# Placement and block size of the per-tile weights held in the shared PSUM bank, and the one-hot helpers that read them

A Trainium2 kernel in Tile, reviewed for correctness before it was run.

## The reference

~~~python
import numpy as np
import jax
import jax.numpy as jnp
def _softmax(x, axis=-1):
    return jax.nn.softmax(x, axis=axis)
def _gelu(x):
    return jax.nn.gelu(x, approximate=True)
def _silu(x):
    return jax.nn.silu(x)
def _sigmoid(x):
    return jax.nn.sigmoid(x)
def _layernorm(x, axis=-1, eps=1e-05):
    m = jnp.mean(x, axis=axis, keepdims=True)
    v = jnp.var(x, axis=axis, keepdims=True)
    return (x - m) / jnp.sqrt(v + eps)
def _scatter_add(tgt, idx, src, axis=0):
    return tgt.at[idx].add(src)
def _segment_sum(src, seg, n):
    return jax.ops.segment_sum(src, seg, n)
kernel_name = 'mk_gnn_resnorm_d1_gnn_r8_859a8e'
def setup_inputs(seed: int=0):
    np.random.seed(seed)
    _w = jnp.asarray
    def _rec_inputs():
        import jax
        import jax.numpy as jnp
        _gk = jax.random.key(seed)
        x = -0.0003713 + 1 * jax.random.normal(jax.random.fold_in(_gk, 1), (12500, 128), jnp.float32)
        src = jax.random.randint(jax.random.fold_in(_gk, 2), (200000,), 0, 12500, jnp.int32)
        dst = jax.random.randint(jax.random.fold_in(_gk, 3), (200000,), 0, 12500, jnp.int32)
        _o = jnp.argsort(dst, stable=True)
        src = src[_o]
        dst = dst[_o]
        edge_type_8 = jax.random.randint(jax.random.fold_in(_gk, 12), (200000,), 0, 8, jnp.int32)
        return (x, src, dst, edge_type_8)
    x, src, dst, edge_type_8 = _rec_inputs()
    def _L0_gnn_setup():
        import jax, jax.numpy as jnp
        import numpy as np
        N_NODES = 12500
        N_EDGES = 200000
        HIDDEN = 128
        N_REL = 8
        N_BASES = 8
        N_LAYERS = 2
        def _rgcn_conv(x, src, dst, et, basis, comp, root, bias):
            W = jnp.einsum('rb,bio->rio', comp, basis)
            xw = jnp.einsum('ni,rio->nro', x, W)
            msgs = xw[src, et]
            seg = dst * N_REL + et
            summed = jax.ops.segment_sum(msgs, seg, num_segments=N_NODES * N_REL)
            cnt = jax.ops.segment_sum(jnp.ones((msgs.shape[0],), x.dtype), seg, num_segments=N_NODES * N_REL)
            mean = summed / jnp.maximum(cnt, 1.0)[:, None]
            agg = mean.reshape(N_NODES, N_REL, HIDDEN).sum(axis=1)
            return agg + x @ root + bias
        key = jax.random.key(seed)
        ks = jax.random.split(key, 8)
        x = jax.random.normal(ks[0], (N_NODES, HIDDEN), dtype=jnp.float32)
        edge_index = jax.random.randint(ks[1], (2, N_EDGES), 0, N_NODES, dtype=jnp.int64)
        edge_type = jax.random.randint(ks[2], (N_EDGES,), 0, N_REL, dtype=jnp.int64)
        s = 1.0 / np.sqrt(HIDDEN)
        basis = jax.random.normal(ks[3], (N_LAYERS, N_BASES, HIDDEN, HIDDEN), dtype=jnp.float32) * s
        comp = jax.random.normal(ks[4], (N_LAYERS, N_REL, N_BASES), dtype=jnp.float32) * (1.0 / np.sqrt(N_BASES))
        root = jax.random.normal(ks[5], (N_LAYERS, HIDDEN, HIDDEN), dtype=jnp.float32) * s
        bias = jnp.zeros((N_LAYERS, HIDDEN), dtype=jnp.float32)
        return {'x': x, 'edge_index': edge_index, 'edge_type': edge_type, 'basis': basis, 'comp': comp, 'root': root, 'bias': bias}
    _L0_gnn_all = _L0_gnn_setup()
    _L0_gnn_in = {k: v for k, v in _L0_gnn_all.items() if k in ('basis', 'comp', 'root', 'bias')}
    del _L0_gnn_all
    return {'x': x, 'src': src, 'dst': dst, 'edge_type_8': edge_type_8, 'L0_gnn_basis': _L0_gnn_in['basis'], 'L0_gnn_comp': _L0_gnn_in['comp'], 'L0_gnn_root': _L0_gnn_in['root'], 'L0_gnn_bias': _L0_gnn_in['bias']}
def reference(x, src, dst, edge_type_8, L0_gnn_basis, L0_gnn_comp, L0_gnn_root, L0_gnn_bias):
    import jax
    import jax.numpy as jnp
    def _L0_gnn_ref(x, edge_index, edge_type, basis, comp, root, bias):
        import jax, jax.numpy as jnp
        import numpy as np
        N_NODES = 12500
        N_EDGES = 200000
        HIDDEN = 128
        N_REL = 8
        N_BASES = 8
        N_LAYERS = 2
        def _rgcn_conv(x, src, dst, et, basis, comp, root, bias):
            W = jnp.einsum('rb,bio->rio', comp, basis)
            xw = jnp.einsum('ni,rio->nro', x, W)
            msgs = xw[src, et]
            seg = dst * N_REL + et
            summed = jax.ops.segment_sum(msgs, seg, num_segments=N_NODES * N_REL)
            cnt = jax.ops.segment_sum(jnp.ones((msgs.shape[0],), x.dtype), seg, num_segments=N_NODES * N_REL)
            mean = summed / jnp.maximum(cnt, 1.0)[:, None]
            agg = mean.reshape(N_NODES, N_REL, HIDDEN).sum(axis=1)
            return agg + x @ root + bias
        src, dst = (edge_index[0], edge_index[1])
        h = x
        for l in range(N_LAYERS):
            h_new = _rgcn_conv(h, src, dst, edge_type, basis[l], comp[l], root[l], bias[l])
            h_new = jax.nn.relu(h_new)
            h = h_new + h
        return h
    edge_index = jnp.stack([src, dst])
    x = _layernorm(x + _L0_gnn_ref(x, edge_index, edge_type_8, L0_gnn_basis, L0_gnn_comp, L0_gnn_root, L0_gnn_bias), axis=-1)
    return x
_drawn_inputs = setup_inputs
def setup_inputs(seed=0):
    import zlib
    import numpy as np
    out = dict(_drawn_inputs(seed))
    spreads = {'L0_gnn_bias': (0.0, 0.1)}
    factors = {}
    for name, (base, spread) in spreads.items():
        noise = np.random.default_rng([zlib.crc32(name.encode()), seed]).standard_normal(out[name].shape)
        drawn = base * np.exp(spread * noise) if base else spread * noise
        out[name] = jnp.asarray(drawn.astype(out[name].dtype))
    for name, factor in factors.items():
        out[name] = (out[name] * factor).astype(out[name].dtype)
    return out
~~~

## The kernel before

This version failed with a data race:

~~~text
RaceCondition: Single-core race (core 0)
READ(cols_135) without proper synchronization with prior op WRITE(cols_135) which is DVE instruction #157, but this READ is only synchronized with DVE instructions through #156.
Prior Instruction I-884 : DVE TensorCopy wait:S[s_PE]>=28 out=[dt.float32@cols_135_set+434:[[512, 128], [1, 64]]] in=[dt.float32@w_73_set:[[1664, 128], [1, 64]]] 
Current Instruction I-885 : DVE TensorTensor out=[dt.float16@arena_85_set+6183:[[38144, 128], [224, 4], [1, 137]]] in=[dt.float16@cols_135_set+295:[[1024, 128], [176, 4], [1, 137]], dt.float16@arena_85_set+15152:[[38144, 128], [224, 4], [1, 137]]] op=AluOpType.is_equal 
~~~

Parts that the change does not touch are left out, as marked.

~~~python
from contextlib import ExitStack
import concourse.bass as bass
import concourse.tile as tile
from concourse import mybir
from concourse.masks import make_identity
from concourse._compat import with_exitstack
F32 = mybir.dt.float32
F16 = mybir.dt.float16
I32 = mybir.dt.int32
U8 = mybir.dt.uint8
BF16 = mybir.dt.bfloat16
AF = mybir.ActivationFunctionType
ALU = mybir.AluOpType
AX = mybir.AxisListType
PSUM = bass.MemoryType.PSUM
DRAM = bass.MemoryType.DRAM
P_MAX = 128
@with_exitstack
def general_path(
    ctx: ExitStack,
    tc: tile.TileContext,
    x: bass.AP,
# ... lines 23 to 30 left out
):
    nc = tc.nc
    P = 128
    N, D = x.shape
    E = src.shape[0]
    L, NB = basis.shape[0], basis.shape[1]
    R = comp.shape[1]
    NT = (N + P - 1) // P
    G = 4
    NACC = 2
    T = -(-E // (P * G)) * G
    NG = T // G
    FULL = E // T
    TAIL = E - FULL * T
    ROWS = NT * P * R
    SPARE = N * R + R
    assert SPARE + P <= ROWS and D == P and FULL == P - 1 and R * NT <= 1024
    const = ctx.enter_context(tc.tile_pool(name="g_const", bufs=1))
    dram = ctx.enter_context(tc.tile_pool(name="g_dram", bufs=1, space=DRAM))
    src_i = const.tile([P, T], I32, name="src_i")
    key_f = const.tile([P, T], F32, name="key_f")
    lo_h = const.tile([P, T], F16, name="lo_h")
    hk_f = const.tile([P, T], F32, name="hk_f")
    pad0 = 96
    with tc.tile_pool(name="g_edges", bufs=1) as ep:
        dst_i = ep.tile([P, T], I32, name="dst_i")
        et_i = ep.tile([P, T], I32, name="et_i")
# ... lines 58 to 62 left out
        ia = ep.tile([P, T], I32, name="ia")
        fa = ep.tile([P, T], F32, name="fa")
        etf = ep.tile([P, T], F32, name="etf")
# ... lines 66 to 70 left out
        ib = ep.tile([P, T], I32, name="ib")
        fb = ep.tile([P, T], F32, name="fb")
# ... lines 73 to 75 left out
    ident = const.tile([P, P], F32, name="ident")
    make_identity(nc, ident)
    jmp = const.tile([P, P], I32, name="jmp")
    nc.gpsimd.iota(jmp, pattern=[[1, P]], base=0, channel_multiplier=-1)
    earlier = const.tile([P, P], F32, name="earlier")
    nc.vector.tensor_scalar(earlier, jmp, 0.0, None, op0=ALU.is_lt)
    lo_io = const.tile([P, P], F16, name="lo_io")
    nc.gpsimd.iota(lo_io, pattern=[[1, P]], base=0, channel_multiplier=0,
                   allow_small_or_imprecise_dtypes=True)
    hk_io = const.tile([P, NT * R], F16, name="hk_io")
    nc.gpsimd.iota(hk_io, pattern=[[1, NT * R]], base=0, channel_multiplier=0,
                   allow_small_or_imprecise_dtypes=True)
    spare = const.tile([P, 1], F32, name="spare")
    nc.gpsimd.iota(spare, pattern=[[0, 1]], base=SPARE, channel_multiplier=1,
                   allow_small_or_imprecise_dtypes=True)
    eps = const.tile([P, 1], F32, name="eps")
    nc.vector.memset(eps, 1e-5)
    FREE = ROWS * D // P
    ZC = FREE // 14
    accs = [[dram.tile([ROWS, D], F32, name=f"acc{l}_{i}") for i in range(NACC)] for l in range(L)]
    h1_d = dram.tile([N, D], F32, name="h1_d")
# ... lines 97 to 101 left out
    w_sb = const.tile([P, L, R + 1, D], F32, name="w_sb")
    bias_sb = const.tile([P, L, D], F32, name="bias_sb")
    x_sb = const.tile([P, NT, D], F32, name="x_sb")
    h1_sb = const.tile([P, NT, D], F32, name="h1_sb")
    inv = const.tile([P, NT * R], F32, name="inv")
    idx = const.tile([P, T], I32, name="idx")
    def weights():
        with tc.tile_pool(name="g_wload", bufs=1) as wp:
            comp_sb = wp.tile([P, L * R * NB], F32, name="comp_sb")
# ... lines 111 to 114 left out
            for l in range(L):
                b_sb = wp.tile([P, NB, D], F32, name="b_sb")
# ... lines 117 to 126 left out
        NF = N // P
# ... lines 128 to 132 left out
    def edges(l, table, cnt):
        AHEAD = 3
        with ExitStack() as es:
            gp = es.enter_context(tc.tile_pool(name=f"g_gp{l}", bufs=AHEAD + 2))
            wk = es.enter_context(tc.tile_pool(name=f"g_wk{l}", bufs=2))
            pk_p = es.enter_context(tc.tile_pool(name=f"g_pk{l}", bufs=3, space=PSUM))
            pa_p = es.enter_context(tc.tile_pool(name=f"g_pa{l}", bufs=3, space=PSUM))
            rows = {}
            def gather(g):
                rows[g] = gp.tile([P, G, D], F32, name="rows")
                for j in range(G):
                    t = g * G + j
                    nc.gpsimd.indirect_dma_start(
                        out=rows[g][:, j, :], out_offset=None, in_=table,
                        in_offset=bass.IndirectOffsetOnAxis(ap=src_i[:, t:t + 1], axis=0))
            for g in range(min(AHEAD, NG)):
                gather(g)
            for g in range(NG):
                ts = slice(g * G, (g + 1) * G)
                pk = pk_p.tile([P, G, P], F32, name="pk")
# ... lines 153 to 155 left out
                same = wk.tile([P, G, P], F32, name="same", bufs=3)
                nc.vector.tensor_tensor(same, pk, key_f[:, ts].unsqueeze(2).to_broadcast([P, G, P]),
                                        op=ALU.is_equal)
                if l == 0:
                    dup = wk.tile([P, G, P], F32, name="dup")
                    nc.vector.tensor_tensor(dup, same, earlier[:, None, :].to_broadcast([P, G, P]),
                                            op=ALU.mult)
                    n_dup = wk.tile([P, G], F32, name="n_dup")
                    nc.vector.tensor_reduce(n_dup, dup, axis=AX.X, op=ALU.max)
                    off = wk.tile([P, G], F32, name="off")
# ... lines 166 to 168 left out
                    lo1 = wk.tile([P, G, P], F16, name="lo1")
# ... lines 170 to 172 left out
                    hk1 = wk.tile([P, G, NT * R], F16, name="hk1")
# ... lines 174 to 183 left out
                pa = pa_p.tile([P, G, D], F32, name="pa")
                for j in range(G):
                    nc.tensor.matmul(pa[:, j, :], same[:, j, :], xg[:, j, :], start=True, stop=True)
                sums = gp.tile([P, G, D], F32, name="sums")
# ... lines 188 to 196 left out
    def nodes(l, h_sb):
        last = l == L - 1
        with ExitStack() as es:
            sp = es.enter_context(tc.tile_pool(name=f"g_sp{l}", bufs=2))
            wk = es.enter_context(tc.tile_pool(name=f"g_nw{l}", bufs=2))
            pt_p = es.enter_context(tc.tile_pool(name=f"g_pt{l}", bufs=2, space=PSUM))
            po_p = es.enter_context(tc.tile_pool(name=f"g_po{l}", bufs=2, space=PSUM))
            for nt in range(NT):
                n0 = nt * P
                n = min(P, N - n0)
                s = []
                for i in range(NACC):
                    si = sp.tile([P, R * D], F32, name=f"s{i}")
# ... lines 210 to 212 left out
                diag = wk.tile([P, R, P], F32, name="diag")
# ... lines 214 to 216 left out
                mT = wk.tile([P, R + 1, P], F32, name="mT")
                for r0 in range(0, R + 1, 4):
                    r1 = min(r0 + 4, R + 1)
                    pt = pt_p.tile([P, 4, P], F32, name=f"pt{r0}", bufs=2)
                    for r in range(r0, r1):
# ... lines 222 to 228 left out
                po = po_p.tile([P, D], F32, name="po")
                for r in range(R + 1):
                    nc.tensor.matmul(po[:n], mT[:, r, :n], w_sb[:, l, r, :], start=(r == 0), stop=(r == R))
                y = wk.tile([P, D], F32, name="y")
                nc.vector.tensor_add(y[:n], po[:n], bias_sb[:n, l, :])
                h_new = wk.tile([P, D], F32, name="h_new") if last else h1_sb[:, nt, :]
# ... lines 235 to 239 left out
                v = wk.tile([P, D], F32, name="v")
                nc.vector.tensor_add(v[:n], h_new[:n], x_sb[:n, nt, :])
                st = wk.tile([P, nc.vector.BN_STATS_DIM], F32, name="st")
                nc.vector.bn_stats(st[:n], v[:n])
                mv = wk.tile([P, nc.vector.BN_AGGR_DIM], F32, name="mv")
                nc.vector.bn_aggr(mv[:n], st[:n])
                rs = wk.tile([P, 1], F32, name="rs")
                nc.scalar.activation(rs[:n], mv[:n, 1:2], AF.Sqrt, bias=eps[:n])
                nc.vector.reciprocal(rs[:n], rs[:n])
                o = wk.tile([P, D], F32, name="o")
                nc.vector.tensor_scalar(o[:n], v[:n], mv[:n, 0:1], rs[:n], op0=ALU.subtract, op1=ALU.mult)
                nc.scalar.dma_start(out[n0:n0 + n, :], o[:n])
    with tc.tile_pool(name="g_cntp", bufs=1, space=PSUM) as cp:
        cnt = cp.tile([P, 2, 512], F32, name="cnt")
        with tc.tile_pool(name="g_zp", bufs=1) as zp:
            zeros = zp.tile([P, ZC], F32, name="zeros")
# ... lines 256 to 267 left out
class Plan:
    def __init__(self, tc, lanes):
        nc = tc.nc
        self.engines = {"PE": nc.tensor, "ACT": nc.scalar, "DVE": nc.vector, "POOL": nc.gpsimd, "SP": nc.sync}
        self.sems = {e: tc.alloc_semaphore(f"s_{e}") for e in self.engines}
        self.lanes = {}
        for kind, n in lanes.items():
            for i in range(n):
                self.sems[kind, i] = tc.alloc_semaphore(f"s_{kind}{i}")
# ... lines 277 to 285 left out
    def add(self, eng, emit, reads=(), writes=(), lane=None, n=1, after=()):
# ... lines 287 to 319 left out
        for d, exact in ((raw, True), (war, False)):
            for p, at in d.items():
                if known.get(p, 0) >= at or waits.get(p, 0) >= at:
                    continue
                if p in self.signals and (self.lazy or not exact):
                    later = [a for a in self.signals[p] if a >= at]
                    at = min(later) if later else at
                waits[p] = max(at, waits.get(p, 0))
        for p in list(waits):
# ... lines 329 to 365 left out
class Ring:
    def __init__(self, pool, n, shape, dtype, name):
        self.name, self.at = name, 0
        self.tiles = n if pool is None else [pool.tile(shape, dtype, name=f"{name}{i}") for i in range(n)]
# ... lines 370 to 387 left out
):
    nc = tc.nc
    P = 128
    N, D = x.shape
    E = src.shape[0]
    L, NB = basis.shape[0], basis.shape[1]
    R = comp.shape[1]
    NT = (N + P - 1) // P
    K = P // R
    T = -(-E // P)
    LAST = E - (T - 1) * P
    B = -(-T // P)
    BF = T // P
    TL = T - BF * P
    Q = 8
    NQ = -(-T // Q)
    G = 8
    NG = -(-T // G)
    GB = P // G
    HALO = 48
    C = P + 2 * HALO
    W = P + HALO
    S4 = 4
    AHEAD = 5
    CLOSE = 2
    LATE = 6
    H = R // 2
    S = 8
    GN = P * S
    NX = -(-N // GN)
    HA = 24
    FIRST = 10
    TABLE = 50
    SOLO = 50
    FLAG = 100
    SOON = 16
    DONE = NT - 4
    FULL = NQ - 4
    CAP = 32
    NW = 76
    BU = P // CAP
    NGR = NT // 3
    SIZE = [3] * (NGR - NT % 3) + [4] * (NT % 3)
    FIRST_OF = [sum(SIZE[:g]) for g in range(NGR)]
    NTL = NGR // BU
    TU = 2
    NU = NTL // TU
    GU = TU * BU
    SEG = R * NW // 2
    EVERY = 3
    TURN = 4
    LATER = NT - 6
    FROM = 1
    ROUTED = list(range(FROM + 7 * EVERY // NU + 1, 192, EVERY))
    NR = len(ROUTED)
    SORT = 96
    RC, RL = 16, 32
    SINGLES = [("SP", 0, range(191, NQ * Q - 80, 56))]
    SINGLE = {(l, t): (i, k) for i, (_, l, ts) in enumerate(SINGLES) for k, t in enumerate(ts)}
    LISTED = (14, NQ - 24)
# ... lines 448 to 453 left out
    const = ctx.enter_context(tc.tile_pool(name="const", bufs=1))
    dram = ctx.enter_context(tc.tile_pool(name="dram", bufs=1, space=DRAM))
    psum = ctx.enter_context(tc.tile_pool(name="psum", bufs=1, space=PSUM))
    def keep(shape, dtype, name):
        return const.tile(shape, dtype, name=name)
    y_d = dram.tile([N * R, D], F32, name="y_d")
    w_d = dram.tile([L, R * D, D], F32, name="w_d")
    h_d = dram.tile([NT, D, P], F32, name="h_d")
# ... lines 462 to 519 left out
    NV = NR * Q
# ... lines 521 to 567 left out
    bank = psum.tile([P, 4 * P], I32, name="cols")
    cols = bank[:, :P].bitcast(F16)
    key_p = bank[:, P:P + 2 * W].bitcast(F16).rearrange("p (b c) -> p b c", b=4)
    s_b = [(psum.tile([P, 4, P], F32, name=f"s{i}"), ("ps", i)) for i in range(2)]
    y_full = (psum.tile([P, 4, P], F32, name="y"), ("py", 0))
    y_b = [(y_full[0][:, 0, :], y_full[1])]
    po_b = [(psum.tile([P, 4, P], F32, name=f"po{i}"), ("po", i)) for i in range(2)]
    pt_b = (psum.tile([P, 4, P], F32, name="pt"), ("pt", 0))
    ct_b = (psum.tile([P, 4, P], F32, name="ct"), ("ct", 0))
# ... lines 577 to 589 left out
    off_d = [dram.tile([len(ts), P], I32, name=f"off_d{i}") for i, (_, _, ts) in enumerate(SINGLES)]
# ... lines 591 to 659 left out
    def single(l, t):
# ... lines 661 to 664 left out
        return hw_b[e][k % 2], [("hw_" + e, k % 2, c) for c in range(P // RC)]
    def singles_in(l, i0, i1):
        return [single(l, i) for i in range(i0, i1) if (l, i) in SINGLE]
    def gather(l, q):
        if q >= NQ:
# ... lines 670 to 684 left out
        fixes = l == 1 and q == SOON // Q
        def some(i0, i1):
            def emit():
                ins = []
                if fixes:
                    ins.append(nc.gpsimd.indirect_dma_start(
                        out=fix_rows, out_offset=None, in_=y_d,
                        in_offset=bass.IndirectOffsetOnAxis(ap=fix_i[:, 0:1], axis=0)))
                for i in range(i0, i1):
                    if (l, i) in SINGLE:
                        continue
# ... lines 696 to 699 left out
            return emit
        i0, n = q * Q, in_quad(q)
        after = [("done", l)] if q >= NQ - LATE else []
        if q == NQ - 2:
            for h in range(2):
                plan.add("POOL", some(i0 + h * 4, i0 + h * 4 + 4), reads, [cell + (h,)], lane="gq", n=4, after=after)
        elif l == 1 and q == NQ - 1:
            for i in range(n):
                plan.add("POOL", some(i0 + i, i0 + i + 1), reads, [cell + (i,)], lane="gq", n=1, after=after)
        else:
            plan.add("POOL", some(i0, i0 + n), reads,
                     [cell + (0,), cell + (1,)] + (fix_rows_c if fixes else []), lane="gq",
                     n=n + fixes - len(singles_in(l, i0, i0 + n)), after=after)
    def gather_left(i):
        t, c = left_rows_b[i % len(left_rows_b)]
# ... lines 715 to 754 left out
    def blocks(a, b0, b1, c0, c1):
        return bass.AP(tensor=a.tensor, offset=a.offset + b0 * P * P + c0,
                       ap=[[P, P], [P * P, b1 - b0], [1, c1 - c0]])
    groups = [(0, 1)] + [(b, min(b + 4, B)) for b in range(1, B, 4)]
    def load_ends(b0, b1):
        for q, a, t, nm in (("ACT", dst, dx, "dx"), ("SP", et, ex, "ex")):
            load(t[:, b0:min(b1, BF), :], blocks(a, b0, min(b1, BF), -HALO, P + HALO), [],
                 [(nm, b) for b in range(b0, min(b1, BF))], q)
            if b1 == B:
                load(t[:TL - 1, BF, :], rows(a, BF * P, TL - 1, -HALO, P + HALO), [("pad", nm)], [(nm, BF)], q)
# ... lines 765 to 839 left out
    def counts(i, alone=False):
# ... lines 841 to 850 left out
        vec(in_turn([lambda b=b: nc.vector.scalar_tensor_tensor(key[:, b], low[:, b], float(R), ex[:, b0 + b],
                                                                op0=ALU.mult, op1=ALU.add) for b in range(nb)]),
            exc + ["low"], ["key"])
        vec(lambda: nc.vector.tensor_copy(bank[:, P:P + nb * W // 2].rearrange("p (b c) -> p b c", b=nb),
                                          key[:, :nb, :W].bitcast(I32)), ["key"], ["keyp"])
        yield
        for s0 in range(1, HALO, S4):
            ss = range(s0, min(s0 + S4, HALO))
            eq, ec = eqs.take()
            for s in ss:
# ... lines 861 to 956 left out
    def check_span():
        dxc = ends("dx", 0, B) + [("dx", 0, n) for n in (1, 2, 3)] + [("pad", "dx")]
        checked.append(True)
        for emit, r, wr in (
            (lambda: nc.vector.tensor_copy(part_f, part), ["part"], "part_f"),
            (lambda: nc.vector.memset(real, 1.0), [], "real"),
            (lambda: nc.vector.tensor_scalar(real[:, BF:B], part_f, float(TL - 1), None, op0=ALU.is_lt),
             ["part_f"], "real"),
            (lambda: nc.vector.tensor_tensor(span, dx[:, :, HALO + P - 1], dx[:, :, HALO], op=ALU.subtract),
             dxc, "span"),
            (lambda: nc.vector.tensor_scalar(span, span, float(K - 1), None, op0=ALU.is_gt), [], "span"),
            (lambda: nc.vector.tensor_tensor(span, span, real, op=ALU.mult), ["real"], "span"),
            (lambda: nc.vector.tensor_reduce(fails[:, B:B + 1], span, axis=AX.X, op=ALU.max), ["span"], ("fails", B)),
            (lambda: nc.vector.tensor_tensor(lsp[:, 0:1], dx[:, BF, HALO + LAST - 1:HALO + LAST],
                                             dx[:, BF, HALO:HALO + 1], op=ALU.subtract), dxc, "lsp0"),
            (lambda: nc.vector.tensor_scalar(lsp[:, 0:1], lsp[:, 0:1], float(K - 1), None, op0=ALU.is_gt), [], "lsp0"),
            (lambda: nc.vector.tensor_scalar(lsp[:, 1:2], part_f, float(TL - 1), None, op0=ALU.is_equal),
             ["part_f"], "lsp1"),
            (lambda: nc.vector.tensor_tensor(fails[:, B + 1:B + 2], lsp[:, 0:1], lsp[:, 1:2], op=ALU.mult),
             ["lsp0", "lsp1"], ("fails", B + 1)),
        ):
            yield vec(emit, r, [wr])
    def check_place():
        for emit, r, wr in (
            (lambda: nc.vector.tensor_scalar(real[:, BF:B], part_f, float(TL), None, op0=ALU.is_lt),
             ["part_f"], "real"),
            (lambda: nc.vector.tensor_tensor(spread, base.rearrange("p b a c -> p b (a c)"),
                                             mine[:, None, :].to_broadcast([P, B, GB]), op=ALU.mult),
             ["base", "mine"], "spread"),
            (lambda: nc.vector.tensor_reduce(off, spread, axis=AX.X, op=ALU.add), ["spread"], "off"),
            (lambda: nc.vector.tensor_tensor(off, first, off, op=ALU.subtract), ["first"], "off"),
            (lambda: nc.vector.tensor_scalar(o2, off, 0.0, None, op0=ALU.is_lt), ["off"], "o2"),
            (lambda: nc.vector.tensor_scalar(off, off, float(2 * P - K), None, op0=ALU.is_gt), [], "off"),
            (lambda: nc.vector.tensor_tensor(off, off, o2, op=ALU.max), ["o2"], "off"),
            (lambda: nc.vector.tensor_tensor(off, off, real, op=ALU.mult), ["real"], "off"),
            (lambda: nc.vector.tensor_reduce(fails[:, B + 2:B + 3], off, axis=AX.X, op=ALU.max), ["off"],
             ("fails", B + 2)),
        ):
            yield vec(emit, r, [wr])
    def fix_list():
        ta, ca = turns.take()
        f, tot, slot, keepers, prod = (ta[:, 0, i * SOON:(i + 1) * SOON] for i in range(5))
        every, after_me = ta[:, 1, :], ta[:, 2, :]
        vals = ta[:, 3, :3 * SOON].rearrange("p (t v) -> p t v", v=3)
        pt, pc = pt_b
        first_d = float(DONE * P * R)
        vec(lambda: nc.vector.tensor_scalar(f, idy[:, :SOON], first_d, None, op0=ALU.is_ge), [("idy", 0)], [ca])
        vec(lambda: nc.vector.tensor_copy(vals[:, :, 0], idy[:, :SOON]), [("idy", 0)], [ca])
        vec(lambda: nc.vector.tensor_scalar(vals[:, :Q, 1], near[:, :Q], float(-P), None, op0=ALU.add),
            [("near", 0)], [ca])
        vec(lambda: nc.vector.tensor_copy(vals[:, Q:, 1], near[:, Q:SOON]), [("near", 0)], [ca])
        yield vec(lambda: nc.vector.tensor_copy(vals[:, :, 2], w[:, :SOON]), [("wt", 0)], [ca])
        vec(lambda: nc.vector.memset(every, 1.0), [], [ca])
        vec(lambda: nc.vector.tensor_scalar(after_me, cols[:, :P], part_f, -1.0, op0=ALU.is_lt, op1=ALU.mult),
            ["cols", "part_f"], [ca])
        def count():
            for j in range(SOON):
                nc.tensor.matmul(pt[:, 0, j:SOON], every, f[:, :SOON - j], start=(j == 0), stop=False)
            return nc.tensor.matmul(pt[:, 0, :SOON], after_me, f, start=False, stop=True)
        pe(count, [ca], [pc])
        yield vec(lambda: nc.vector.tensor_tensor(slot, pt[:, 0, :SOON], f, op=ALU.mult), [pc], [ca])
        vec(lambda: nc.vector.tensor_reduce(tot[:, 0:1], slot, axis=AX.X, op=ALU.max), [], [ca])
        vec(lambda: nc.vector.tensor_scalar(fails[:, B + 3:B + 4], tot[:, 0:1], float(P), None, op0=ALU.is_gt),
            [ca], [("fails", B + 3)])
        yield vec(lambda: nc.vector.tensor_scalar(slot, slot, -1.0, None, op0=ALU.add), [], [ca])
        for half in range(2):
            hots = []
            for part4 in range(2):
                tb, cb = turns.take()
                hots.append((tb, cb))
                t0 = half * Q + part4 * 4
                yield vec(in_turn([lambda i=i, tb=tb, t0=t0: nc.vector.tensor_scalar(
                    tb[:, i, :], cols[:, :P], slot[:, t0 + i:t0 + i + 1], None, op0=ALU.is_equal) for i in range(4)]),
                    ["cols", ca], [cb])
            def collect(half=half, hots=hots):
                for i in range(Q):
                    last = nc.tensor.matmul(pt[:, 0, :3], hots[i // 4][0][:, i % 4, :], vals[:, half * Q + i, :],
                                            start=(i == 0), stop=(i == Q - 1))
                return last
            pe(collect, [ca] + [cb for _, cb in hots], [pc])
            if half == 0:
                turns.take()
                yield vec(lambda: nc.vector.tensor_copy(fix, pt[:, 0, :3]), [pc], ["fix"])
            else:
                yield vec(lambda: nc.vector.tensor_add(fix, pt[:, 0, :3], fix), [pc], ["fix"])
        vec(lambda: nc.vector.tensor_copy(fix_i, fix[:, 0:1]), ["fix"], ["fix_i"])
        vec(lambda: nc.vector.tensor_scalar(keepers, f, -1.0, 1.0, op0=ALU.mult, op1=ALU.add), [], [ca])
        yield vec(lambda: nc.vector.tensor_tensor(prod, vals[:, :, 0], keepers, op=ALU.mult), [], [ca])
        vec(lambda: nc.vector.tensor_copy(idy[:, :SOON], prod), [ca], [("idy", 0)])
        yield vec(lambda: nc.vector.tensor_tensor(w[:, :SOON], vals[:, :, 2], keepers, op=ALU.mult), [ca], [("wt", 0)])
    def check_all():
        pt, pc = pt_b
        pb = pt.rearrange("p b t -> p (b t)")
        pe(lambda: nc.tensor.matmul(pb[0:1, :B + 6], ones, fails, start=True, stop=True),
           ["ones"] + [("fails", b) for b in range(B + 6)], [pc])
        vec(lambda: nc.vector.tensor_reduce(nb_f, pb[0:1, :B + 6], axis=AX.X, op=ALU.max), [pc], ["nb_f"])
        vec(lambda: nc.vector.tensor_copy(bad, nb_f), ["nb_f"], ["bad"])
    def rows_of(j):
        return min(P, N - j * P)
    def tiles_of(g):
        return min(G, T - g * G)
    def in_quad(q):
        return min(Q, T - q * Q)
    dms, sT, ys, pl, ym = {}, {}, {}, {}, {}
    acc, carry, vs, xs, xT, wide = {}, {}, {}, {}, {}, {}
    w_p = bank[:, P + SEG + 2:P + SEG + 2 + 8 * Q].bitcast(F32)
    in_bank = [None]
    def in_psum(l, q):
        b = q // 8
        n = min(T, 8 * Q * (b + 1)) - 8 * Q * b
        if in_bank[0] == (l, b):
            return []
        in_bank[0] = l, b
        return [lambda: nc.vector.tensor_copy(w_p[:, :n], w[:, 8 * Q * b:8 * Q * b + n])]
    def hots(t, ids, q, n, m):
        i0, j0 = q * Q, q % 8 * Q
        return [lambda: nc.vector.tensor_tensor(t, cols[:, None, :m].to_broadcast([P, n, m]),
                                                ids[:, i0:i0 + n].unsqueeze(2).to_broadcast([P, n, m]),
                                                op=ALU.is_equal),
                lambda: nc.vector.tensor_tensor(t, t, w_p[:, j0:j0 + n].unsqueeze(2).to_broadcast([P, n, m]),
                                                op=ALU.mult)]
    def slot_hots(q):
        t, c = dms2[q] = dm2_r.take()
        o, oc = pl[q] = pl2_r.take()
        vec(in_turn(in_psum(1, q) + hots(t, kr, q, Q, 2 * K) + [lambda: nc.vector.tensor_scalar(o, cols, pos[:, q // (2 * R), q % (2 * R):q % (2 * R) + 1], None,
                                               op0=ALU.is_equal)]),
            ["cols", "rel", ("wt", q * Q // P), "pos"], new(c) + new(oc))
        plan.mark("DVE")
    def onehot(l, q, g=None):
        if l == 1 and q < FULL and q not in ROUTED:
            slot_hots(q)
            if q != SOON // Q:
                return
            vec(lambda: nc.vector.tensor_scalar(fix_dm, cols[:, :2 * P], fix[:, 1:2], fix[:, 2:3], op0=ALU.is_equal,
                                                op1=ALU.mult), ["cols", "fix"], fix_dm_c)
            plan.mark("DVE")
            return
        if q >= NQ and (g is None or g < 0):
            return
        if l == 1 and q in ROUTED:
            i = ROUTED.index(q)
            o, c = pl[q] = pl2_r.take()
            vec(lambda: nc.vector.tensor_scalar(o[:NW], cols[:NW], pos2[:NW, i:i + 1], None,
                                                op0=ALU.is_equal), ["cols", "pos2"], new(c))
            d, dc = left_dm_b[i % 2]
            vec(lambda: nc.vector.tensor_scalar(d, cols, left[:, i, 1:2], wl[:, i:i + 1], op0=ALU.is_equal,
                                                op1=ALU.mult), ["cols", left_b[1] + (i,), wl_b[1]], new(dc))
            plan.mark("DVE")
            return
        emits, reads, cells = [], ["cols"], []
        if q < NQ:
            if l == 0:
                t = dm_t[:, q % 4 // 2, :].rearrange("p (b t c) -> p b t c", b=2, t=Q)[:, q % 2]
                cells += [("dm", q % 4)]
            else:
                t = dm_t[:, q % 2, :].rearrange("p (t c) -> p t c", t=Q)
                cells += [("dm", 2 * (q % 2)), ("dm", 2 * (q % 2) + 1)] + dm_home_c
            dms[l, q] = (t, list(cells))
            wide, ids = (P, kr) if l == 0 else (2 * P, near)
            if l == 0 and 4 <= q < NQ - 2:
                n = in_quad(q)
                emits += in_psum(l, q) + hots(t[:, :n, :wide], ids, q, n, wide)
            else:
                for i in range(q * Q, q * Q + in_quad(q)):
                    emits.append(lambda i=i: nc.vector.tensor_scalar(
                        t[:, i - q * Q, :wide], cols[:, :wide], ids[:, i:i + 1], w[:, i:i + 1], op0=ALU.is_equal,
                        op1=ALU.mult))
            b = q * Q // P
            reads += [("kr" if l == 0 else "near", b), ("wt", b)]
        if g is not None and g >= 0:
            m = tiles_of(g) * K
            o, c = pl[g] = pl_r.take()
            emits.append(lambda: nc.vector.tensor_scalar(
                o[:m], cols[:m], pos[:m, g // (2 * R), g % (2 * R):g % (2 * R) + 1], None, op0=ALU.is_equal))
            reads.append("pos")
            cells.append(c)
        for i, (e, r, c) in enumerate(between):
            emits.insert(2 * i + 1, e)
            reads += r
            cells += c
        between.clear()
        vec(in_turn(emits), reads, cells)
        plan.mark("DVE")
    def shape_of(n):
        m = min(GN, N - n * GN)
        return (P, S) if m == GN else (m // 2, 2)
    def in_rows(a, n):
        p, k = shape_of(n)
        return a[n * GN:n * GN + p * k, :].rearrange("(p s) d -> p (s d)", s=k)
    ends_at = [(j, rows_of(j)) for j in range((NX - 1) * S, NT)]
    assert len(ends_at) == 2
    def load_x(n):
        if n >= NX:
            return
        p, k = shape_of(n)
        t, c = xs[n] = xg_r.take()
        if n == NX - 1:
            for s, (j, p) in enumerate(ends_at):
                load(t[:p, s, :], x[j * P:j * P + p, :], [], [c])
            return
        load(t[:p, :k, :].rearrange("p s d -> p (s d)"), in_rows(x, n), [], [c])
    def by_slot(t, n):
        p, k = shape_of(n)
        return t[:, :p * k].rearrange("f (p s) -> f s p", s=k)
    def turn_x(n, h):
        p, k = shape_of(n)
        pt, pc = pt_b
        m = min(4, k)
        def first_step():
            t, c = xs[n]
            if h == 0:
                xT[n] = wide_r.take()
            def emit():
                for s in range(m):
                    r = ends_at[s][1] if n == NX - 1 else p
                    last = nc.tensor.transpose(pt[:, s, :r], t[:r, 4 * h + s, :], ident[:r, :r])
                return last
            pe(emit, [c, "ident"], [pc])
        def second_step(copy=copy):
            o, oc = xT[n]
            if n == NX - 1:
# ... lines 1178 to 1188 left out
    def means(o, half=None):
        t, c = rows_g[0, o]
        d, dc = dms[0, o]
        n = in_quad(o)
        def some(i0, i1):
            def emit():
                for i in range(i0, i1):
                    one = single(0, o * Q + i)
                    last = nc.tensor.matmul(s_b[i // 4][0][:, i % 4, :], t[:, i, :] if one is None else one[0],
# ... lines 1198 to 1206 left out
    def take_means(o, half=None):
# ... lines 1208 to 1211 left out
        for h in range(-(-n // 4)) if half is None else (half,):
            m = min(4, n - 4 * h)
            s, sc = s_b[h]
            copy(t[:, :, 4 * h:4 * h + m, :].rearrange("p r t k -> p t r k"),
# ... lines 1216 to 1333 left out
    nodes = nodes_b[0].bitcast(F16)[:, :4]
    segs_p, nodes_p = bank[:, P:P + SEG].bitcast(F16), bank[:, P + SEG:P + SEG + 2].bitcast(F16)
    ta, tb = (b[0].rearrange("p (n k) -> p n k", k=Q) for b in (ta_b, tb_b))
    ti = ta_b[0].bitcast(I32).rearrange("p (n k) -> p n k", k=Q)
# ... lines 1338 to 1340 left out
    lo_d = dram.tile([NR, NGR, CAP], F16, name="lo_d")
    sc_d = dram.tile([NR, 2, NGR * CAP], F32, name="sc_d")
# ... lines 1343 to 1507 left out
    def left_lists():
# ... lines 1509 to 1512 left out
        vec(lambda: nc.vector.reciprocal(wl, wl), [], [wl_b[1]])
        vec(lambda: nc.vector.scalar_tensor_tensor(wl, left[:, :, 0], 1.0, wl, op0=ALU.min, op1=ALU.mult),
            cells, [wl_b[1]])
    def check_ranks():
# ... lines 1517 to 1521 left out
    HC = 3 * GU * CAP + sum(n > 3 for n in SIZE) * CAP
# ... lines 1523 to 1543 left out
    rows_b = [home("dm", TU * P, "picked", i) for i in range(3)]
    slot_b = [spare(2 * SEG, "slot", i) for i in range(5)]
    slot_b += [home(("sT1", "idx", "idx")[i], 2 * SEG, "slot", 5 + i) for i in range(3)]
    sum_b = [home(("yr0", "yr1")[i], 2 * SEG, "sum", i) for i in range(2)]
    segs_b = home("yr1", SEG, "segs")
    rows2_b = [home("dm", P, "rows2", i) for i in range(2)]
    left_rows_b = [spare(P, "left_rows", i) for i in range(5)]
# ... lines 1551 to 1571 left out
    misc = po_b[1]
    def turn_rows(j0, b, bc):
        j1 = min(j0 + TURN, NT)
        def first_step():
            def emit():
                for j in range(j0, j1):
                    n = rows_of(j)
                    last = nc.tensor.transpose(b[:n, j - j0, :], hT[:, j * P:j * P + n], ident)
                return last
            pe(emit, [("h", j) for j in range(j0, j1)] + ["ident"], [bc])
        def second_step(copy=copy):
            parts = [(j0, j1)] if rows_of(j1 - 1) == P else [(j0, j1 - 1), (j1 - 1, j1)]
            for a, c in parts:
                n = rows_of(a)
                copy(hT[:n, a * P:c * P].rearrange("p (j d) -> p j d", d=P), b[:n, a - j0:c - j0, :], [bc],
                     [("h", j) for j in range(a, c)])
        return first_step, second_step
    def turn_last():
        for x, j0 in enumerate(range(LATER, NT, TURN)):
            a, b = turn_rows(j0, *(pt_b, y_full)[x])
            a()
            plan.mark("PE")
# ... lines 1594 to 1674 left out
    def add_up(t):
# ... lines 1676 to 1678 left out
        def emit():
            for x, v in enumerate(at_u):
                o = slot_b[(i * NTL + v) % len(slot_b)][0]
                for k, (b, _) in enumerate(seg_b):
                    last = nc.tensor.matmul(b.rearrange("p t d -> p (t d)")[:, :SEG], g[:, x * P:(x + 1) * P],
                                            o[:, k * SEG:(k + 1) * SEG], start=v == 0, stop=v == NTL - 1)
            return last
        pe(emit, [gc] + [slot_b[(i * NTL + v) % len(slot_b)][1] for v in at_u], [c for _, c in seg_b])
        plan.mark("PE")
        if u == NU - 1:
            t_s, sc = sum_b[i % 2]
            for k, (b, bc) in enumerate(seg_b):
                copy(t_s[:, k * SEG:(k + 1) * SEG], b.rearrange("p t d -> p (t d)")[:, :SEG], [bc],
                     new(sc + (k,)) if (sc + (k,)) in old else [sc + (k,)])
                plan.mark("ACT")
# ... lines 1694 to 1739 left out
    def begin_routes():
        vec(lambda: nc.vector.tensor_copy(segs[:, :2 * P], cols), ["cols"], new(segs_b[1]))
        for a in range(2 * P, 2 * SEG, 2 * P):
            n = min(2 * P, 2 * SEG - a)
            vec(lambda a=a, n=n: nc.vector.tensor_scalar(segs[:, a:a + n], cols[:, :n], float(a), None, op0=ALU.add),
                ["cols"], [segs_b[1]])
        vec(lambda: nc.vector.tensor_copy(bank[:, P:P + SEG], segs_b[0].bitcast(I32)), [segs_b[1]], ["keyp", "numbers"])
        vec(lambda: nc.vector.tensor_copy(bank[:, P + SEG:P + SEG + 2], nodes_b[0][:, :2].bitcast(I32)),
            [nodes_b[1]], ["numbers"])
        for i in range(2):
# ... lines 1750 to 1797 left out
    def add_rows(q, k, opens, last, between_last=None):
# ... lines 1799 to 1804 left out
        if root_in:
            ht, hc = hb[k][0][:, :rows_of(k)], hb[k][1]
            more += [hc, ("w", 1, R)]
        def some(i0, i1):
            def emit():
                for i in range(i0, i1):
                    ins = nc.tensor.matmul(a, t[:, i, :], d[:, i, :],
                                           start=(opens and i == 0), stop=(last and i == n - 1))
# ... lines 1813 to 1844 left out
    def last_norm(i):
# ... lines 1846 to 1851 left out
        A, M = nc.vector.BN_STATS_DIM, nc.vector.BN_AGGR_DIM
# ... lines 1853 to 1868 left out
    def norm(n):
# ... lines 1870 to 1873 left out
        A, M = nc.vector.BN_STATS_DIM, nc.vector.BN_AGGR_DIM
        z = xt[:p]
        halves = [(h, min(4, k - 4 * h)) for h in range(-(-k // 4))]
        b, bc = misc
        def turn(h, m):
            def emit():
                for s in range(m):
                    last = nc.tensor.transpose(b[:p, s, :], by_slot(vt, n)[:, 4 * h + s, :], ident)
                return last
            pe(emit, [vc + (j,) for j in range(n * S, min(n * S + S, NT))] + ["ident"], [bc])
            plan.mark("PE")
        def add(h, m):
# ... lines 1886 to 1940 left out
    vec(lambda: nc.vector.tensor_copy(cols_h, iota_f), ["iota"], [("carry", 0)])
    vec(lambda: nc.vector.tensor_copy(bank[:, :P], cols_h.bitcast(I32)), [("carry", 0)], ["cols"])
    for q in range(AHEAD):
        gather(0, q)
# ... lines 1945 to 2238 left out
):
    nc = tc.nc
    flag = ctx.enter_context(tc.tile_pool(name="flag", bufs=1))
    bad = flag.tile([1, 1], I32, name="bad")
# ... lines 2243 to 2254 left out
_INS = ["x", "src", "dst", "edge_type_8", "L0_gnn_basis", "L0_gnn_comp", "L0_gnn_root", "L0_gnn_bias"]
_OUTS = [((12500, 128), "float32")]
def kernel(**inputs):
# ... lines 2258 to 2264 left out
    for name in _INS:
        a = _np.ascontiguousarray(inputs[name])
        arrays[f"in_{name}_dram"] = a
        args.append(nc.dram_tensor(f"in_{name}_dram", a.shape, _mybir.dt.from_np(a.dtype), kind="ExternalInput").ap())
    for i, (shape, dtype) in enumerate(_OUTS):
        dt = _mybir.dt.from_np(_np.dtype(dtype))
        args.append(nc.dram_tensor(f"out_{i}_dram", shape, dt, kind="ExternalOutput").ap())
# ... lines 2272 to 2277 left out
~~~

## The change

The one-hot matrices for a quad of edge tiles are built by two wide Vector instructions, a compare and a multiply, and the weights for the multiply sit in the same PSUM bank as the column numbers. The weight area overlapped the keys that the duplicate count still reads, so it moves to the free words behind the keys. Only 32 words are free there, so each refill now carries four quads of weights instead of eight, and the index arithmetic in `in_psum` and `hots` follows.

~~~diff
--- before.py
+++ after.py
@@ -1058,19 +1058,19 @@
     def in_quad(q):
         return min(Q, T - q * Q)
     dms, sT, ys, pl, ym = {}, {}, {}, {}, {}
     acc, carry, vs, xs, xT, wide = {}, {}, {}, {}, {}, {}
-    w_p = bank[:, P + SEG + 2:P + SEG + 2 + 8 * Q].bitcast(F32)
+    w_p = bank[:, P + 2 * W:P + 2 * W + 4 * Q].bitcast(F32)
     in_bank = [None]
     def in_psum(l, q):
-        b = q // 8
-        n = min(T, 8 * Q * (b + 1)) - 8 * Q * b
+        b = q // 4
+        n = min(T, 4 * Q * (b + 1)) - 4 * Q * b
         if in_bank[0] == (l, b):
             return []
         in_bank[0] = l, b
-        return [lambda: nc.vector.tensor_copy(w_p[:, :n], w[:, 8 * Q * b:8 * Q * b + n])]
+        return [lambda: nc.vector.tensor_copy(w_p[:, :n], w[:, 4 * Q * b:4 * Q * b + n])]
     def hots(t, ids, q, n, m):
-        i0, j0 = q * Q, q % 8 * Q
+        i0, j0 = q * Q, q % 4 * Q
         return [lambda: nc.vector.tensor_tensor(t, cols[:, None, :m].to_broadcast([P, n, m]),
                                                 ids[:, i0:i0 + n].unsqueeze(2).to_broadcast([P, n, m]),
                                                 op=ALU.is_equal),
                 lambda: nc.vector.tensor_tensor(t, t, w_p[:, j0:j0 + n].unsqueeze(2).to_broadcast([P, n, m]),
~~~

## The check

The check is the build for the chip, then a run in the instruction-level simulator with its race detector on. The run must end, and the outputs must be finite and agree with the reference within bounds. The ways it can end:

A. it passes
B. a data race: two accesses to the same memory (SBUF, PSUM or DRAM) that nothing orders, a PSUM bank conflict among them
C. a semaphore race: a wait that different increments can meet, or an increment or clear that is not ordered with a wait and can change what the wait sees
D. deadlock or hang: instructions wait on each other for ever, whether the build finds the cycle, the simulator stops, or the run times out
E. NaN or inf turns up in an output or on the way
F. wrong values: finite, but they differ from the reference by more than the check allows
G. a read of memory that was never written or still holds another tile's data, or an access out of bounds
H. the build refuses the kernel: no space, an operand or instruction that the hardware rules do not allow, or a check of the builder such as low-precision accumulation
I. the chip stops the program with an error

## The review, before the run

**Layout of the bank.** `bank` is `[P, 4 * P]` I32, so 512 words in one 2 KiB bank.
- `cols` takes words 0 to 127.
- With `W = P + HALO = 176`, `key_p` takes 128 to 479.
- `SEG = 8 * 76 // 2 = 304`, so `segs_p` takes 128 to 431 and `nodes_p` 432 to 433.
- The old `w_p` was 434 to 497, which cut into the fourth key block. The reported race is that overlap.
- The new `w_p` is 480 to 511: exactly 32 words, inside the bank, clear of keys and route numbers in the code shown. That race is closed.

**Indices.** `T = 1563` and `NQ = 196`. Block `b = q // 4` holds tiles 32b to 32b+31, and `j0 = q % 4 * Q` is 0, 8, 16 or 24. The last quad through `hots` in layer 0 is 193: b = 48, n = 27, and it reads columns 8 to 15. In layer 1 the last is below 192. The 32-tile blocks never straddle a `("wt", b)` cell of 128 tiles, so the declared read covers the whole copy. `in_bank` is keyed on `(l, b)`, so skipping a routed quad does not leave a stale block behind.

**Operand rules.** The compare reads `cols` from PSUM and ids from SBUF. The multiply reads `t` from SBUF and `w_p` from PSUM. Each has one PSUM input, as the Trainium skill's PSUM page requires. The refill writes fp32 words, which is legal. Space is unchanged.

**Order inside one `vec`: the least trusted place.** `hots` returns two instructions. The first writes `t` with `is_equal`. The second is `tensor_tensor(t, t, w_p[...], op=ALU.mult)` and reads the `t` just written. Both go through `in_turn` in a single `vec`, so `Plan` sees one operation with one set of reads and writes. It cannot place a wait between the two.

The earlier failure shows what `in_turn` does. I-884, the refill, and I-885, the `between` compare, came from one such list. I-885 carried no wait, and the detector called it synchronised only through #156, not #157. So `in_turn` inserts no wait between neighbours, and Vector program order alone does not satisfy the detector for a read after a write. The skill's VectorE page agrees: the pipeline drain does not make a same-engine read-after-write safe.

In `slot_hots` the list is refill (first call of a block), compare, multiply, then the `o` compare. Compare and multiply are always neighbours, and no `between` entry is inserted there.

In `onehot` for layer 0, `emits.insert(2 * i + 1, e)` may put a count compare between them. With `between` empty the pair is adjacent. "Through #156" might mean that the detector accepts a distance of two. That would spare interleaved quads and the refill-to-multiply pair, but not the adjacent ones. If it does not mean that, the first multiply at layer 0, quad 4 is already caught, on `t` or on `w_p`.

The refill's write of `w_p` is also named in no cell, so `Plan` never orders it against the multiplies. The old run stopped at the instruction right after the first refill, before any multiply had executed, so this pair has never been tested.

**Other suspicions.**
- Refill against an earlier multiply's read of `w_p`: same engine, write after read.
- `fix_list` rewrites `w[:, :SOON]` under `("wt", 0)`, and the layer 1 refill declares that cell as a read.
- Numerics: the compare yields 0 or 1, and one product with fp32 weights rounds once, as the fused form did.
- Semaphore counts: no cell, lane or mark changes, so a new deadlock is unlikely.
- Uninitialised words: every column of `w_p` that is read lies within the refilled `n`.

Adding a semaphore wait between compare and multiply, for example as two `vec` calls with `t`'s cell and a `w_p` cell, would settle it.

Chances: A 7%, B 86%, C 1%, D 1%, E 0.5%, F 2%, G 1%, H 1%, I 0.5%.

Forecast: B

## The result

The version failed with a data race.

~~~text
RaceCondition: Single-core race (core 0)
READ(dm_112) without proper synchronization with prior op WRITE(dm_112) which is DVE instruction #159, but this READ is only synchronized with DVE instructions through #156.
Prior Instruction I-886 : DVE TensorTensor out=[dt.float32@dm_112_set:[[4096, 128], [1, 1024]]] in=[dt.float16@cols_135_set:[[1024, 128], [0, 8], [1, 128]], dt.float32@kr_72_set+32:[[1664, 128], [1, 8], [0, 128]]] op=AluOpType.is_equal 
Current Instruction I-888 : DVE TensorTensor out=[dt.float32@dm_112_set:[[4096, 128], [1, 1024]]] in=[dt.float32@dm_112_set:[[4096, 128], [1, 1024]], dt.float32@cols_135_set+480:[[512, 128], [1, 8], [0, 128]]] op=AluOpType.mult 
~~~

## The repair

A later version passed the same check. Against the failing version:

~~~diff
--- before.py
+++ after.py
@@ -1064,29 +1064,31 @@
     def in_psum(l, q):
         b = q // 4
         n = min(T, 4 * Q * (b + 1)) - 4 * Q * b
         if in_bank[0] == (l, b):
             return []
         in_bank[0] = l, b
         return [lambda: nc.vector.tensor_copy(w_p[:, :n], w[:, 4 * Q * b:4 * Q * b + n])]
     def hots(t, ids, q, n, m):
         i0, j0 = q * Q, q % 4 * Q
-        return [lambda: nc.vector.tensor_tensor(t, cols[:, None, :m].to_broadcast([P, n, m]),
+        return (lambda: nc.vector.tensor_tensor(t, cols[:, None, :m].to_broadcast([P, n, m]),
                                                 ids[:, i0:i0 + n].unsqueeze(2).to_broadcast([P, n, m]),
                                                 op=ALU.is_equal),
                 lambda: nc.vector.tensor_tensor(t, t, w_p[:, j0:j0 + n].unsqueeze(2).to_broadcast([P, n, m]),
-                                                op=ALU.mult)]
+                                                op=ALU.mult))
     def slot_hots(q):
         t, c = dms2[q] = dm2_r.take()
         o, oc = pl[q] = pl2_r.take()
-        vec(in_turn(in_psum(1, q) + hots(t, kr, q, Q, 2 * K) + [lambda: nc.vector.tensor_scalar(o, cols, pos[:, q // (2 * R), q % (2 * R):q % (2 * R) + 1], None,
+        same, scaled = hots(t, kr, q, Q, 2 * K)
+        vec(in_turn([same] + in_psum(1, q) + [lambda: nc.vector.tensor_scalar(o, cols, pos[:, q // (2 * R), q % (2 * R):q % (2 * R) + 1], None,
                                                op0=ALU.is_equal)]),
-            ["cols", "rel", ("wt", q * Q // P), "pos"], new(c) + new(oc))
+            ["cols", "rel", ("wt", q * Q // P), "pos"], new(c) + new(oc) + ["w_p"])
+        vec(scaled, ["w_p"], c if isinstance(c, list) else [c])
         plan.mark("DVE")
     def onehot(l, q, g=None):
         if l == 1 and q < FULL and q not in ROUTED:
             slot_hots(q)
             if q != SOON // Q:
                 return
             vec(lambda: nc.vector.tensor_scalar(fix_dm, cols[:, :2 * P], fix[:, 1:2], fix[:, 2:3], op0=ALU.is_equal,
                                                 op1=ALU.mult), ["cols", "fix"], fix_dm_c)
             plan.mark("DVE")
@@ -1109,39 +1111,43 @@
                 t = dm_t[:, q % 4 // 2, :].rearrange("p (b t c) -> p b t c", b=2, t=Q)[:, q % 2]
                 cells += [("dm", q % 4)]
             else:
                 t = dm_t[:, q % 2, :].rearrange("p (t c) -> p t c", t=Q)
                 cells += [("dm", 2 * (q % 2)), ("dm", 2 * (q % 2) + 1)] + dm_home_c
             dms[l, q] = (t, list(cells))
             wide, ids = (P, kr) if l == 0 else (2 * P, near)
             if l == 0 and 4 <= q < NQ - 2:
                 n = in_quad(q)
-                emits += in_psum(l, q) + hots(t[:, :n, :wide], ids, q, n, wide)
+                same, scaled = hots(t[:, :n, :wide], ids, q, n, wide)
+                emits += [same] + in_psum(l, q)
             else:
                 for i in range(q * Q, q * Q + in_quad(q)):
                     emits.append(lambda i=i: nc.vector.tensor_scalar(
                         t[:, i - q * Q, :wide], cols[:, :wide], ids[:, i:i + 1], w[:, i:i + 1], op0=ALU.is_equal,
                         op1=ALU.mult))
             b = q * Q // P
             reads += [("kr" if l == 0 else "near", b), ("wt", b)]
         if g is not None and g >= 0:
             m = tiles_of(g) * K
             o, c = pl[g] = pl_r.take()
             emits.append(lambda: nc.vector.tensor_scalar(
                 o[:m], cols[:m], pos[:m, g // (2 * R), g % (2 * R):g % (2 * R) + 1], None, op0=ALU.is_equal))
             reads.append("pos")
             cells.append(c)
+        then = [] if q >= NQ or l or not 4 <= q < NQ - 2 else [(scaled, dms[l, q][1])]
         for i, (e, r, c) in enumerate(between):
             emits.insert(2 * i + 1, e)
             reads += r
             cells += c
         between.clear()
-        vec(in_turn(emits), reads, cells)
+        vec(in_turn(emits), reads, cells + (["w_p"] if then else []))
+        for e, c in then:
+            vec(e, ["w_p"] + c, c)
         plan.mark("DVE")
     def shape_of(n):
         m = min(GN, N - n * GN)
         return (P, S) if m == GN else (m // 2, 2)
     def in_rows(a, n):
         p, k = shape_of(n)
         return a[n * GN:n * GN + p * k, :].rearrange("(p s) d -> p (s d)", s=k)
     ends_at = [(j, rows_of(j)) for j in range((NX - 1) * S, NT)]
     assert len(ends_at) == 2
~~~

## Which parts matter

Each of these was run through the same check:

- only the part of the repair at lines 1081 to 1083 (from `vec(in_turn(in_psum(1, q) + hots(t, kr, q, Q, 2 * K) + [lambda: nc.vec`) of the failing version: failed with a data race, as before
- only the part of the repair at lines 1118 to 1118 (from `emits += in_psum(l, q) + hots(t[:, :n, :wide], ids, q, n, wide)`) of the failing version: failed with a data race ("RaceCondition: Single-core race (core 0) / READ(sT0_113) without proper synchronization with prior op WRITE(sT0_113) which is DVE instruction #2074, but this READ is only synchronized with DVE instructions through #2072. / Prior Instruction I-27080 : DVE TensorTensor out=[dt.float32@sT0_113_set:[[1024, 128], [1, 256]]] in=[dt.float16@cols_135_set:[[1024, 128], [0, 8], [1, 32]], dt.float32@kr_72_set:[[1664, 128], [1, 8], [0, 32]]] op=AluOpType.is_equal ")
- the repair without its part at lines 1138 to 1138 (from `vec(in_turn(emits), reads, cells)`) of the failing version: gave wrong values ("output 0 (12500, 128): relative error 5.347e-01 (under 2e-2 is asked for); farthest at (9151, 50): 4.364046096801758 for 0.3553010821342468")

## Why

**The fault.** `hots` returns two Vector instructions. The first writes `t` with `is_equal`. The second is `nc.vector.tensor_tensor(t, t, w_p[...], op=ALU.mult)` and reads `t` back. In `onehot`, `emits += in_psum(l, q) + hots(...)` puts both into one list, and `vec(in_turn(emits), reads, cells)` hands that list to `Plan` as one operation. Waits are worked out per operation, so none can fall between the two.

**Which trip.** The compare reads `kr_72_set+32`. Since `i0 = q * Q` and `Q = 8`, q is 4, the first layer 0 quad that satisfies `4 <= q < NQ - 2`. The multiply reads `cols_135_set+480`, the new `w_p` at `j0 = 0`.

**The message.** At q = 4 the list starts as refill, compare, multiply. `emits.insert(2 * i + 1, e)` puts count steps at positions 1 and 3, giving refill, count step, compare, count step, multiply. This fits the numbers. The earlier run printed the refill as I-884 (#157) and a count compare as I-885. This run prints the `is_equal` as I-886 (#159) and the multiply as I-888, which leaves I-887 for the second count step. I-887 itself is not printed.

In both runs the reader was synchronised only through #156, the instruction before the list. Neither program order nor one instruction in between satisfied the detector. By the same count the refill (#157) was unsynchronised with the multiply's read of `w_p`; the tool named only `dm_112`.

The layout change did its own job: I-885's earlier complaint about `cols_135` is gone. It did not introduce the compare and multiply pair, which the version before already had; that run stopped at I-885, ahead of both.

**The repair.** The compare stays in the list and the multiply becomes an operation of its own:
- In `onehot`, `same, scaled = hots(...)` with `emits += [same] + in_psum(l, q)` takes the multiply out. `for e, c in then: vec(e, ["w_p"] + c, c)` issues it afterwards, reading the one-hot's cells and `w_p`.
- In `slot_hots`, `vec(scaled, ["w_p"], ...)` also issues it afterwards, with `w_p` as its read and the one-hot's cells as its writes.
- The name `"w_p"` is now written by the list and read by the multiply. `Plan` can therefore order the refill before its readers, and a later refill after earlier readers.

This is a cure: the dependence is declared and can get a wait.

**What the part runs decide.**
- The `slot_hots` part alone left the race as before, because the first failing site is in `onehot`.
- Line 1118 alone dropped the layer 0 multiply, and the run went on to race on `sT0_113`. That is `slot_hots` at q = 0: `kr` offset 0, 32 columns. The write was #2074, synchronised through #2072. So both sites carry the fault.
- The repair without line 1138 leaves out the separate layer 0 multiply. No race is reported, but the layer 0 one-hots that go through `hots` stay unweighted and the relative error is 5.347e-01.

The brackets changed from list to tuple in `hots` order nothing.

**Not settled.** No run isolates the `"w_p"` name, or the move of the refill behind the compare. The body of `in_turn` is left out; its lack of waits is inferred from the messages. The full repair without its `slot_hots` part is not run; with the tuple from `hots`, the old `in_psum(1, q) + hots(...)` would add a list to a tuple, which Python refuses. With the list kept, the `sT0_113` race suggests that it would race there.

## On a chip

Nothing shown settles whether this pair would go wrong on a chip. The Trainium skill's VectorE page says that the drain does not make a same-engine read-after-write safe, and it measured stale reads of a just-written tail and of `[P,1]` scalars. It also says that one intervening Vector instruction removes the effect in those cases, and I-887 seems to be such an instruction here; where the pair is adjacent, a whole-tile read in the writer's order is not among the measured cases.

## The review in hindsight

The forecast was right, and so was the cause. The deciding step was reading the earlier failure as evidence about the helper: "I-884, the refill, and I-885, the `between` compare, came from one such list. I-885 carried no wait". From that it concluded that `in_turn` inserts no wait, and it carried this over to the compare and multiply in `hots`. It also saw that the old run "stopped at the instruction right after the first refill, before any multiply had executed", so the refill and the multiply that reads `w_p` had never been tested as a pair.

It named layer 0, quad 4 as the place if distance did not help, and that is where the run failed, on `t`. It also picked out `slot_hots`, which a part run later confirmed.

One point stayed open: whether "through #156" meant that a distance of two is accepted. The run answers no, since one instruction number lies between I-886 and I-888. The earlier message fitted both readings: #156 was two before the reader and also the last instruction before the list. The hedge was therefore fair.

Its proposed remedy, two `vec` calls with `t`'s cell and a `w_p` cell, is what the repair does.

## What to carry to other kernels

When one fused instruction is split into a write and a read of the same tile, check that the scheduler sees two operations. In this kernel a list issued as one operation got no wait inside it, and neither Vector program order nor an interleaved instruction satisfied the race detector. Give every staging buffer a name in the dependence lists, and look for every caller of the helper: here a second site raced once the first no longer did. A run that stops at its first race says nothing about the instructions behind it.
